# A change to a kernel

A Trainium2 kernel in Tile for eight cores. Each change is traced through the code before it is run; then its result is given, and at the end why.

## The inputs

From the reference program:

~~~python
kernel_name = 'mk_seq_postln_d1_jaxref_r4_96a1fb'
_drawn_inputs = setup_float32
def setup_float32(seed: int=0):
    np.random.seed(seed)
    _w = jnp.asarray
    def _L0_attn_setup():
        import jax, jax.numpy as jnp
        import numpy as np
        B, T, D, H = (4, 512, 256, 16)
        HD = D // H
        NEG = -np.finfo(np.float32).max
        key = jax.random.key(0)
        ks = jax.random.split(key, 9)
        s = 1.0 / np.sqrt(D)
        return {'x': jax.random.normal(ks[0], (B, T, D), jnp.float32), 'wq': jax.random.normal(ks[1], (D, D), jnp.float32) * s, 'bq': jax.random.normal(ks[2], (D,), jnp.float32) * 0.02, 'wk': jax.random.normal(ks[3], (D, D), jnp.float32) * s, 'bk': jax.random.normal(ks[4], (D,), jnp.float32) * 0.02, 'wv': jax.random.normal(ks[5], (D, D), jnp.float32) * s, 'bv': jax.random.normal(ks[6], (D,), jnp.float32) * 0.02, 'wo': jax.random.normal(ks[7], (D, D), jnp.float32) * s, 'bo': jax.random.normal(ks[8], (D,), jnp.float32) * 0.02}
    _L0_attn_in = _L0_attn_setup()
    def _L0_ffn_setup():
        import jax, jax.numpy as jnp
        import numpy as np
        D_MODEL = 256
        D_FF = 1024
        NUM_EXPERTS = 8
        B, N = (16, 256)
        key = jax.random.key(0)
        ks = jax.random.split(key, 7)
        s_in = 1.0 / np.sqrt(D_MODEL)
        s_ff = 1.0 / np.sqrt(D_FF)
        return {'x': jax.random.normal(ks[0], (B, N, D_MODEL), dtype=jnp.float32), 'Wr': jax.random.uniform(ks[1], (D_MODEL, NUM_EXPERTS), jnp.float32, -s_in, s_in), 'br': jax.random.uniform(ks[2], (NUM_EXPERTS,), jnp.float32, -s_in, s_in), 'W1': jax.random.uniform(ks[3], (NUM_EXPERTS, D_MODEL, D_FF), jnp.float32, -s_in, s_in), 'b1': jax.random.uniform(ks[4], (NUM_EXPERTS, D_FF), jnp.float32, -s_in, s_in), 'W2': jax.random.uniform(ks[5], (NUM_EXPERTS, D_FF, D_MODEL), jnp.float32, -s_ff, s_ff), 'b2': jax.random.uniform(ks[6], (NUM_EXPERTS, D_MODEL), jnp.float32, -s_ff, s_ff)}
    _L0_ffn_in = _L0_ffn_setup()
    _d = {'L0_attn_x': _L0_attn_in['x'], 'L0_attn_wq': _L0_attn_in['wq'], 'L0_attn_bq': _L0_attn_in['bq'], 'L0_attn_wk': _L0_attn_in['wk'], 'L0_attn_bk': _L0_attn_in['bk'], 'L0_attn_wv': _L0_attn_in['wv'], 'L0_attn_bv': _L0_attn_in['bv'], 'L0_attn_wo': _L0_attn_in['wo'], 'L0_attn_bo': _L0_attn_in['bo'], 'L0_ffn_Wr': _L0_ffn_in['Wr'], 'L0_ffn_br': _L0_ffn_in['br'], 'L0_ffn_W1': _L0_ffn_in['W1'], 'L0_ffn_b1': _L0_ffn_in['b1'], 'L0_ffn_W2': _L0_ffn_in['W2'], 'L0_ffn_b2': _L0_ffn_in['b2']}
    _x0 = _d['L0_attn_x']
    _d['L0_attn_x'] = jax.random.normal(jax.random.fold_in(jax.random.key(0), 1), (4, 1024, 256), dtype=_x0.dtype)
    del _x0
    return _d
def setup_float32(seed=0):
    import zlib
    import numpy as np
    out = dict(_drawn_inputs(seed))
    spreads = {}
    factors = {'L0_attn_bq': 8.0,
     'L0_attn_bk': 64.0,
     'L0_attn_bo': 2.962,
     'L0_ffn_b1': 4.001,
     'L0_ffn_b2': 3.171,
     'L0_attn_bv': 2.737}
    for name, (base, spread) in spreads.items():
        noise = np.random.default_rng([zlib.crc32(name.encode()), seed]).standard_normal(out[name].shape)
        drawn = base * np.exp(spread * noise) if base else spread * noise
        out[name] = jnp.asarray(drawn.astype(out[name].dtype))
    for name, factor in factors.items():
        out[name] = (out[name] * factor).astype(out[name].dtype)
    return out
def setup_inputs():
    return {k: jnp.asarray(v).astype(jnp.bfloat16) for k, v in setup_float32(0).items()}
~~~

## The kernel

This version passes the check below.

~~~python
import concourse.bass as bass
from concourse import mybir
from concourse.libnrt import get_dma_mask_from_physical, logical_to_physical_core_id, PhysicalAddress
from concourse.masks import make_identity
BF = mybir.dt.bfloat16
F32 = mybir.dt.float32
I32 = mybir.dt.int32
U32 = mybir.dt.uint32
ACT = mybir.ActivationFunctionType
ALU = mybir.AluOpType
ET = mybir.EngineType
EPS = 1e-5
GROUP = [list(range(8))]
def input_shard_spec():
    return {"L0_attn_x": (("core_a", "core_b"), None, None)}
def _route(arm, target):
    rp = logical_to_physical_core_id(target, arm.node_id_4)
    pa = PhysicalAddress.from_phys(rp, arm.node_id_4)
    return pa, get_dma_mask_from_physical(arm.pa.phys, rp)
def kernel(tc, ins, outs):
    nc = tc.nc
    out = outs[0]
    V, S, G, PE = nc.vector, nc.scalar, nc.gpsimd, nc.tensor
    x = ins["L0_attn_x"]
    with tc.sbuf_pool(name="sb", bufs=1) as sb, tc.sbuf_pool(name="wk", bufs=2) as wk, \
            tc.psum_pool(name="ps", bufs=1) as ps:
        xn = sb.tile([128, 8, 256], BF, name="xn")
        wq = sb.tile([128, 2, 256], BF, name="wq")
        wkk = sb.tile([128, 2, 256], BF, name="wkk")
        wv = sb.tile([128, 2, 256], BF, name="wv")
        wo = sb.tile([128, 2, 256], BF, name="wo")
        brow = sb.tile([6, 128], BF, name="brow")
        b1row = sb.tile([64, 128], BF, name="b1row")
        bo = sb.tile([1, 256], BF, name="bo")
        b2 = sb.tile([128, 8, 256], BF, name="b2")
        br = sb.tile([1, 8], BF, name="br")
        wr = sb.tile([128, 2, 8], BF, name="wr")
        xo = sb.tile([128, 4, 256], BF, name="xo")
        w1 = sb.tile([128, 8, 2, 1024], BF, name="w1")
        w2 = sb.tile([128, 8, 8, 256], BF, name="w2")
        xv = x[0].rearrange("(n p) d -> p n d", p=128)
        def wview(nm):
            return ins[nm].rearrange("(k p) f -> p k f", p=128)
        wz = sb.tile([128, 512], BF, name="wz")
        ident = sb.tile([128, 128], BF, name="ident")
        V.memset(ident[:], 0.0)
        V.memset(wz[:], 0.0)
        make_identity(nc, ident[:], nomemset=True)
        V.memset(b2[:], 0.0)
        nc.sync.dma_start(out=xn[:, 0:2], in_=xv[:, 0:2])
        S.dma_start(out=wq[:], in_=wview("L0_attn_wq"))
        nc.sync.dma_start(out=wkk[:], in_=wview("L0_attn_wk"))
        for i, nm in enumerate(("L0_attn_bq", "L0_attn_bk", "L0_attn_bv")):
            S.dma_start(out=brow[2 * i:2 * i + 2, :], in_=ins[nm].rearrange("(m p) -> m p", p=128))
        nc.sync.dma_start(out=xn[:, 2:4], in_=xv[:, 2:4])
        S.dma_start(out=wv[:], in_=wview("L0_attn_wv"))
        for t in range(2, 4):
            nc.sync.dma_start(out=xn[:, 2 * t:2 * t + 2], in_=xv[:, 2 * t:2 * t + 2])
        par_sp = nc.sync.partition_id() % 2
        nc.sync.dma_start(out=wo[:], in_=wview("L0_attn_wo"))
        nc.sync.dma_start(
            out=xo[:].rearrange("p n (o d) -> p n o d", o=1),
            in_=x[0].rearrange("(n p two) d -> p n two d", p=128, two=2)[:, :, bass.ds(par_sp, 1), :])
        nc.sync.dma_start(out=bo[:], in_=ins["L0_attn_bo"].rearrange("(o f) -> o f", o=1))
        nc.sync.dma_start(out=wr[:], in_=ins["L0_ffn_Wr"].rearrange("(k p) f -> p k f", p=128))
        nc.sync.dma_start(out=br[:], in_=ins["L0_ffn_br"].rearrange("(o f) -> o f", o=1))
        nc.sync.dma_start(out=b2[0:1], in_=ins["L0_ffn_b2"].rearrange("(o e) f -> o e f", o=1))
        nc.sync.dma_start(out=b1row[:], in_=ins["L0_ffn_b1"].rearrange("e (f p) -> (e f) p", p=128))
        for e in range(8):
            nc.sync.dma_start(out=w1[:, e], in_=ins["L0_ffn_W1"][e].rearrange("(k p) f -> p k f", p=128))
            nc.sync.dma_start(out=w2[:, e], in_=ins["L0_ffn_W2"][e].rearrange("(k p) f -> p k f", p=128))
        warm = sb.tile([1, 1], F32, name="warm")
        V.memset(warm[:], 0.0)
        S.activation(warm[:], warm[:], ACT.Exp)
        qmask = sb.tile([128, 2], F32, name="qmask")
        V.memset(qmask[:], 1.0)
        for a in range(4):
            G.affine_select(out=qmask[32 * a:32 * a + 32, 0:1], in_=qmask[32 * a:32 * a + 32, 0:1], pattern=[[0, 1]],
                            compare_op=ALU.is_ge, fill=0.0, base=15, channel_multiplier=-1)
            G.affine_select(out=qmask[32 * a:32 * a + 32, 1:2], in_=qmask[32 * a:32 * a + 32, 1:2], pattern=[[0, 1]],
                            compare_op=ALU.is_ge, fill=0.0, base=-16, channel_multiplier=1)
        m2 = sb.tile([128, 2, 64], BF, name="m2")
        V.memset(m2[:], 1.0)
        for c in range(2):
            G.affine_select(out=m2[0:64, c], in_=m2[0:64, c], pattern=[[1, 64]], compare_op=ALU.is_ge, fill=0.0,
                            base=0, channel_multiplier=-1)
            G.affine_select(out=m2[64:128, c], in_=m2[64:128, c], pattern=[[1, 64]], compare_op=ALU.is_ge, fill=0.0,
                            base=-(1 - c), channel_multiplier=-1)
        par_g = G.partition_id() % 2
        mask = sb.tile([128, 2, 64], BF, name="mask")
        for r in range(2):
            G.tensor_copy(mask[:, r:r + 1, :], m2[:, bass.ds(par_g, 1), :])
        ones = sb.tile([128, 1], BF, name="ones")
        V.memset(ones[:], 1.0)
        onesr = sb.tile([128, 128], BF, name="onesr")
        G.memset(onesr[:], 0.0)
        G.memset(onesr[0:1, :], 1.0)
        epst = sb.tile([128, 1], F32, name="epst")
        V.memset(epst[:], EPS)
        NP = 4
        pbuf = []
        for i in range(NP):
            pb = sb.tile([128, 2, 2, 1024], BF, name=f"pb{i}")
            V.memset(pb[:, :, :, 0:64], 0.0)
            pbuf.append(pb)
        va = []
        for t in range(4):
            v_ = sb.tile([128, 2, 16, 17], BF, name=f"va{t}")
            V.memset(v_[:, :, :, 16:17], 1.0)
            va.append(v_)
        rc = sb.tile([1, 8], F32, name="rc")
        V.memset(rc[:], 0.0)
        ev_t = [sb.tile([128, 8, 256], BF, name=f"every{t}") for t in range(4)]
        wrf = sb.tile([128, 2, 8], F32, name="wrf")
        brh = sb.tile([1, 8], F32, name="brh")
        def bank(k, dt=F32):
            n = 512 if dt == F32 else 1024
            return ps.tile([128, n], dt, name=f"bank{k}", tag=f"bank{k}{n}", bufs=1, offset=2048 * k)
        def mi(dt=F32):
            return bank(6, dt)
        def obank():
            return bank(7)
        scn = [0]
        def sct():
            k = scn[0] % 3
            scn[0] += 1
            return ps.tile([128, 2, 512], F32, name=f"sc{k}", tag=f"sc{k}", bufs=1, offset=4096 * k)
        wb = obank()
        for _ in range(5):
            PE.matmul(wb[:], lhsT=wz[:, 0:128], rhs=wz[:], start=True, stop=True)
        par_pe = PE.partition_id() % 2
        bcol = sb.tile([128, 6], F32, name="bcol")
        xT = [sb.tile([128, 2, 2, 2, 64], BF, name=f"xT{t}") for t in range(4)]
        kT = [sb.tile([128, 2, 256], BF, name=f"kT{t}") for t in range(4)]
        qT = [sb.tile([128, 2, 2, 128], BF, name=f"qT{t}") for t in range(4)]
        def ch_x(t, p, act=False):
            for kt in range(2):
                for b in range(2):
                    c = (kt * 2 + b) * 128
                    PE.transpose(p[:, c:c + 128], xn[:, 2 * t + b, kt * 128:kt * 128 + 128], ident[:])
            for kt in range(2):
                src = p[:, kt * 256:kt * 256 + 256].rearrange("p (b i two) -> p b two i", b=2, two=2)
                (S.copy if act else V.tensor_copy)(xT[t][:, kt], src)
        def ch_q(t, p, ms=(0, 1)):
            for m in ms:
                for kt in range(2):
                    PE.matmul(p[:, m * 128:m * 128 + 128], lhsT=wq[:, kt, m * 128:m * 128 + 128],
                              rhs=xT[t][:, kt, :, bass.ds(par_pe, 1), :].rearrange("p b o i -> p b (o i)"),
                              start=kt == 0, stop=kt == 1)
            for m in ms:
                V.scalar_tensor_tensor(
                    qT[t][:, m], p[:, m * 128:m * 128 + 128].unsqueeze(1).to_broadcast([128, 2, 128]), bcol[:, m:m + 1],
                    qmask[:].unsqueeze(2).to_broadcast([128, 2, 128]), op0=ALU.add, op1=ALU.mult)
        def ch_k(t, p, act=False, ms=(0, 1)):
            for m in ms:
                for kt in range(2):
                    PE.matmul(p[:, m * 256:m * 256 + 256], lhsT=wkk[:, kt, m * 128:m * 128 + 128],
                              rhs=xT[t][:, kt].rearrange("p b two i -> p (b two i)"), start=kt == 0, stop=kt == 1)
            if act:
                for m in ms:
                    S.activation(kT[t][:, m], p[:, m * 256:m * 256 + 256], ACT.Identity, bias=bcol[:, 2 + m:3 + m])
            else:
                V.tensor_tensor(kT[t][:], p[:, 0:512].rearrange("p (m k) -> p m k", m=2),
                                bcol[:, 2:4].unsqueeze(2).to_broadcast([128, 2, 256]), op=ALU.add)
        def ch_v(t, p):
            for b in range(2):
                for kt in range(2):
                    PE.matmul(p[:, b * 256:b * 256 + 256], lhsT=xT[t][:, kt, b].rearrange("p two i -> p (two i)"),
                              rhs=wv[:, kt], start=kt == 0, stop=kt == 1)
            V.tensor_copy(va[t][:, :, :, 0:16], p[:, 0:512].rearrange("p (b h d) -> p b h d", b=2, h=16))
        def s_piece(dst, t, u, g, s, k):
            m, rg = u // 2, 2 * (u % 2) + g
            rows = slice(32 * rg, 32 * rg + 32)
            q = qT[t][rows, m, s, 64:128] if k == 2 * t + 1 else qT[t][rows, m, s, 0:128]
            PE.matmul(dst, lhsT=kT[k // 2][rows, m, (k % 2) * 128:(k % 2) * 128 + 128], rhs=q, start=True, stop=True,
                      tile_position=(32 * rg, 0))
        def units(t):
            d = [2 * t + 1, 2 * t]
            rest = list(range(2 * t))
            if t == 0:
                return [[(0, d), (1, d)]]
            if t == 1:
                return [[(s, d + rest)] for s in range(2)]
            if t == 2:
                return [[(0, d), (1, d)], [(0, rest)], [(1, rest)]]
            return [[(0, d + rest[:2])], [(0, rest[2:])], [(1, d + rest[:2])], [(1, rest[2:])]]
        def poff(t, k):
            return 64 if k == 2 * t + 1 else 128 if k == 2 * t else 256 + 128 * k
        def unit(t, u, pb, un):
            sp = sct()
            col = 0
            segs = []
            for s, blks in un:
                c0 = col
                for k in blks:
                    w = 64 if k == 2 * t + 1 else 128
                    for g in range(2):
                        s_piece(sp[:, g, col:col + w], t, u, g, s, k)
                    col += w
                segs.append((s, col - c0, poff(t, blks[0])))
            s, w, o = segs[0]
            n = len(segs)
            if n == 2:
                S.activation(pb[:, :, :, o:o + w], sp[:, :, 0:2 * w].rearrange("p g (s w) -> p g s w", s=2),
                             ACT.Exp, scale=0.25)
            else:
                S.activation(pb[:, :, s, o:o + w], sp[:, :, 0:w], ACT.Exp, scale=0.25)
            if un[0][1][0] == 2 * t + 1:
                tgt = pb[:, :, s:s + n, 64:192]
                V.tensor_tensor(tgt, tgt, mask[:].rearrange("p a b -> p (a b)").unsqueeze(1).unsqueeze(1)
                                .to_broadcast([128, 2, n, 128]), op=ALU.mult)
        def pv(t, u, s, pb, o):
            for g in range(2):
                h = 8 * (u // 2) + 2 * (2 * (u % 2) + g) + s
                blks = [2 * t + 1, 2 * t] + list(range(2 * t))
                for i, k in enumerate(blks):
                    off = 0 if k == 2 * t + 1 else poff(t, k)
                    PE.matmul(o[:, h, :], lhsT=pb[:, g, s, off:off + 128], rhs=va[k // 2][:, k % 2, h, :],
                              start=i == 0, stop=i == len(blks) - 1)
        bop = sb.tile([128, 256], BF, name="bop")
        G.memset(bop[:], 0.0)
        bvb = sb.tile([128, 2], BF, name="bvb")
        x1 = [sb.tile([128, 256], BF, name=f"x1_{t}") for t in range(4)]
        x1T = sb.tile([128, 2, 512], BF, name="x1T")
        c012 = sb.tile([128, 2], F32, name="c012")
        c3 = sb.tile([128, 2], F32, name="c3")
        b1T = sb.tile([128, 64], F32, name="b1T")
        def rstd_dve(var):
            nv = wk.tile([128, 1], F32, name="nv")
            V.tensor_scalar(nv[:], var, scalar1=EPS, scalar2=-0.5, op0=ALU.add, op1=ALU.mult)
            ve = wk.tile([128, 1], F32, name="ve")
            V.tensor_scalar(ve[:], var, scalar1=EPS, scalar2=None, op0=ALU.add)
            y = wk.tile([128, 1], F32, name="y")
            V.tensor_scalar(y[:].bitcast(I32), ve[:].bitcast(I32), scalar1=-0.5, scalar2=float(0x5f3759df),
                            op0=ALU.mult, op1=ALU.add)
            a = wk.tile([128, 1], F32, name="a")
            for _ in range(3):
                V.scalar_tensor_tensor(a[:], y[:], nv[:], y[:], op0=ALU.mult, op1=ALU.mult)
                V.scalar_tensor_tensor(y[:], a[:], 1.5, y[:], op0=ALU.add, op1=ALU.mult)
            return y
        def rstd_act(var):
            sd = wk.tile([128, 1], F32, name="sd")
            S.activation(sd[:], var, ACT.Sqrt, bias=epst[:])
            y = wk.tile([128, 1], F32, name="yy")
            V.reciprocal(y[:], sd[:])
            return y
        def stats(y_ps):
            st = wk.tile([128, 6], F32, name="st")
            V.bn_stats(out=st[:], in_=y_ps)
            mv = wk.tile([128, 2], F32, name="mv")
            V.bn_aggr(out=mv[:], in_=st[:])
            return mv
        def scale_shift(dst, src, mv, r):
            V.tensor_scalar(dst, src, scalar1=mv[:, 0:1], scalar2=r[:], op0=ALU.subtract, op1=ALU.mult)
        def p_bo():
            p = mi()
            for kt in range(2):
                PE.matmul(p[0:1, 0:256], lhsT=bvb[:, kt:kt + 1], rhs=wo[:, kt], start=kt == 0, stop=False)
            PE.matmul(p[0:1, 0:256], lhsT=ones[0:1, :], rhs=bo[:], start=False, stop=True)
            V.tensor_copy(bop[0:1, :], p[0:1, 0:256])
        def p_b1():
            p = mi(BF)
            PE.transpose(p[:, 0:64], b1row[:], ident[0:64, 0:64])
            V.tensor_copy(b1T[:], p[:, 0:64])
        at_ = {}
        def p_norm(t, o):
            rec = wk.tile([128, 16], F32, name="rec")
            V.reciprocal(rec[:], o[:, :, 16])
            at = wk.tile([128, 16, 16], BF, name="at")
            V.tensor_tensor(at[:], o[:, :, 0:16], rec[:].unsqueeze(2).to_broadcast([128, 16, 16]), op=ALU.mult)
            at_[t] = at
        def p_at(t):
            p = mi(BF)
            at = at_[t]
            for kt in range(2):
                PE.transpose(p[:, kt * 128:kt * 128 + 128], at[:, 8 * kt:8 * kt + 8, :].rearrange("p h d -> p (h d)"),
                             ident[:])
            aT = wk.tile([128, 2, 128], BF, name="aT")
            V.tensor_copy(aT[:].rearrange("p a b -> p (a b)"), p[:, 0:256])
            at_[t] = aT
        def spin(k):
            w = bank(2)
            for _ in range(k):
                PE.matmul(w[:], lhsT=wz[:, 0:128], rhs=wz[:], start=True, stop=True)
        def p_y(t, last):
            y = mi()
            PE.matmul(y[:, 0:256], lhsT=ident[:], rhs=xo[:, t], start=True, stop=False)
            PE.matmul(y[:, 0:256], lhsT=onesr[:], rhs=bop[:], start=False, stop=False)
            for kt in range(2):
                PE.matmul(y[:, 0:256], lhsT=at_[t][:, kt], rhs=wo[:, kt], start=False, stop=kt == 1)
            if last:
                spin(4)
                mv = stats(y[:, 0:256])
                scale_shift(x1[t][:], y[:, 0:256], mv, rstd_act(mv[:, 1:2]))
            else:
                ys = wk.tile([128, 256], F32, name="ys")
                V.tensor_copy(ys[:], y[:, 0:256])
                mv = stats(ys[:])
                scale_shift(x1[t][:], ys[:], mv, rstd_dve(mv[:, 1:2]))
        def p_cx(t, last):
            p = mi()
            pb = p[:].bitcast(BF)
            for kt in range(2):
                PE.matmul(p[:, 256 + kt:257 + kt], lhsT=x1[t][:, kt * 128:kt * 128 + 128], rhs=ones[:], start=True, stop=True)
            if last:
                V.tensor_copy(c3[:], p[:, 256:258])
                p = bank(0, BF)
                pb = p[:]
            for kt in range(2):
                PE.transpose(pb[:, kt * 128:kt * 128 + 128], x1[t][:, kt * 128:kt * 128 + 128], ident[:])
            dst = x1T[:, :, t * 128:t * 128 + 128]
            src = pb[:, 0:256].rearrange("p (a b) -> p a b", a=2)
            if last:
                S.copy(dst, src)
                return
            V.tensor_copy(dst, src)
            if t == 0:
                V.tensor_copy(c012[:], p[:, 256:258])
            else:
                V.tensor_tensor(c012[:], c012[:], p[:, 256:258], op=ALU.add)
        def main(cc):
            cc.wait_entry_barrier(synchronizes=[rc[:]] + [e[:] for e in ev_t])
            with tc.manual_schedule(engines={ET.PE, ET.Activation}):
                attention()
            G.tensor_copy(wrf[:], wr[:])
            G.tensor_scalar(brh[:], br[:], scalar1=0.5, scalar2=None, op0=ALU.mult)
            router(cc)
        def attention():
            b0, b1, b2_, b3, b4, b5 = bank(0, BF), bank(1, BF), bank(2, BF), bank(3, BF), bank(4), bank(5)
            for kt, p in ((0, b0), (1, b1)):
                for b in range(2):
                    PE.transpose(p[:, b * 128:b * 128 + 128], xn[:, b, kt * 128:kt * 128 + 128], ident[:])
                src = p[:, 0:256].rearrange("p (b i two) -> p b two i", b=2, two=2)
                (S.copy if kt else V.tensor_copy)(xT[0][:, kt], src)
            PE.transpose(b2_[:, 0:6], brow[:], ident[0:6, 0:6])
            V.tensor_copy(bcol[:], b2_[:, 0:6])
            ch_x(1, b3, act=True)
            ch_q(0, b4, (0,))
            ch_k(0, b5, True, (0,))
            g6, g7 = mi(), obank()
            ch_q(0, g6, (1,))
            ch_k(0, g7, True, (1,))
            G.tensor_copy(bvb[:], bcol[:, 4:6])
            def extra(n):
                if n == 2:
                    ch_q(1, mi())
                    ch_k(1, obank())
                if n == 3:
                    ch_v(0, mi())
                    ch_v(1, obank())
            fill = {}
            def at(n, f):
                while n in fill:
                    n += 1
                fill[n] = f
            def chunk_at(t, steps):
                fs = (lambda: ch_x(t, mi(BF)), lambda: ch_q(t, mi()), lambda: ch_k(t, mi()), lambda: ch_v(t, mi()))
                for st, f in zip(steps, fs):
                    at(st, f)
            chunk_at(2, (5, 7, 8, 10))
            chunk_at(3, (13, 15, 17, 20))
            at(12, p_bo)
            at(36, p_b1)
            post_at = {0: (11, 14, 18), 1: (16, 19, 22), 2: (28, 30, 34)}
            for t, (a_, y_, c_) in post_at.items():
                at(a_, lambda t=t: p_at(t))
                at(y_, lambda t=t: p_y(t, False))
                at(c_, lambda t=t: p_cx(t, False))
            pvs = []
            n = q = 0
            for t in range(4):
                o = [None]
                for u in range(4):
                    pb = pbuf[q % NP]
                    q += 1
                    us = units(t)
                    for i, un in enumerate(us):
                        unit(t, u, pb, un)
                        extra(n)
                        done = {0: ((0, 1),), 1: ((0,), (1,)), 2: ((), (0,), (1,)), 3: ((), (0,), (), (1,))}[t][i]
                        for s in done:
                            pvs.append((n + 3, t, u, s, pb, o))
                        if n in fill:
                            fill.pop(n)()
                        while pvs and pvs[0][0] <= n:
                            run_pv(pvs.pop(0))
                        n += 1
            assert not fill, fill
            while pvs:
                run_pv(pvs.pop(0))
        def run_pv(item):
            _, t, u, s, pb, o = item
            if o[0] is None:
                o[0] = obank()
            ov = o[0][:, 0:272].rearrange("p (h d) -> p h d", h=16)
            pv(t, u, s, pb, ov)
            if u == 3 and s == 1:
                if t == 3:
                    sq = sb.tile([1, 1], F32, name="sq")
                    S.activation(sq[:], pb[0:1, 0, 1, 1023:1024], ACT.Sqrt)
                p_norm(t, ov)
                if t == 3:
                    spin(2)
                    p_at(3)
                    p_y(3, True)
                    p_cx(3, True)
        def router(cc):
            pr = bank(1)
            for i, c in enumerate((c012, c3)):
                for kt in range(2):
                    PE.matmul(pr[0:1, 0:8], lhsT=c[:, kt:kt + 1], rhs=wrf[:, kt], start=i + kt == 0, stop=i + kt == 2)
            sc = sb.tile([1, 8], F32, name="scr")
            V.scalar_tensor_tensor(sc[:], pr[0:1, 0:8], 1.0 / 1024.0, brh[:], op0=ALU.mult, op1=ALU.add)
            wp = bank(2)
            for _ in range(5):
                PE.matmul(wp[:], lhsT=ident[:], rhs=x1T[:, 0], start=True, stop=True)
            for arm in tc.SwitchCoreId([ET.Pool], n=128):
                pa, _ = _route(arm, arm.logical ^ 1)
                cc.remote_dma(rc[:], sc[:], remote_sem=cc.sems[4], pid=pa.pnc, routing_id=pa.rid, dma_engine_mask=0x1)
            cc.wait_inc(cc.sems[4], 1, acquire=[rc[:]])
            tot = sb.tile([1, 8], F32, name="tot")
            V.tensor_add(tot[:], sc[:], rc[:])
            mx = sb.tile([1, 8], F32, name="mx")
            ix = sb.tile([1, 8], U32, name="ix")
            V.max(mx[:], tot[:])
            V.max_index(ix[:], mx[:], tot[:])
            ev = nc.values_load(ix[0:1, 0:1], engines=[ET.PE, ET.Activation, ET.DVE], min_val=0, max_val=7,
                                skip_runtime_bounds_check_because="max_index over eight scores is in 0..7")
            with tc.manual_schedule(engines={ET.PE, ET.Activation, ET.DVE}):
                ffn(cc, ev)
        def ffn(cc, ev):
            b1v = b1T[:].rearrange("p (e f) -> p e f", e=8)
            hT = [sb.tile([128, 512], BF, name=f"hT{f}") for f in range(8)]
            for f in range(8):
                ph = bank(f % 4)
                for kt in range(2):
                    PE.matmul(ph[:], lhsT=w1[:, bass.ds(ev, 1), kt, f * 128:f * 128 + 128].rearrange("p o f -> p (o f)"),
                              rhs=x1T[:, kt], start=kt == 0, stop=kt == 1)
                if f % 2 == 0:
                    S.activation(hT[f][:], ph[:], ACT.Relu, bias=b1v[:, bass.ds(ev, 1), f])
                else:
                    V.tensor_scalar(hT[f][:], ph[:], scalar1=b1v[:, bass.ds(ev, 1), f], scalar2=0.0,
                                    op0=ALU.add, op1=ALU.max)
            ys = [bank(4 + t) for t in range(4)]
            pend = []
            def finish(t, yy, mv, sd):
                r = wk.tile([128, 1], F32, name="yy")
                V.reciprocal(r[:], sd[:])
                scale_shift(ev_t[t][:, 0], yy, mv, r)
            for t in range(4):
                yy = ys[t][:, 0:256]
                PE.matmul(yy, lhsT=ident[:], rhs=x1[t][:], start=True, stop=False)
                PE.matmul(yy, lhsT=onesr[:], rhs=b2[:, bass.ds(ev, 1), :].rearrange("p o f -> p (o f)"), start=False, stop=False)
            for t in range(4):
                yy = ys[t][:, 0:256]
                for f in range(8):
                    PE.matmul(yy, lhsT=hT[f][:, t * 128:t * 128 + 128],
                              rhs=w2[:, bass.ds(ev, 1), f, :].rearrange("p o f -> p (o f)"), start=False, stop=f == 7)
                mv = stats(yy)
                sd = wk.tile([128, 1], F32, name="sd")
                S.activation(sd[:], mv[:, 1:2], ACT.Sqrt, bias=epst[:])
                pend.append((t, yy, mv, sd))
                if t:
                    finish(*pend.pop(0))
            finish(*pend.pop(0))
            for arm in tc.SwitchCoreId([ET.Pool, ET.SP], n=128):
                me = arm.logical % 8
                root = arm.logical - me
                for t in range(4):
                    if me:
                        pa, mk = _route(arm, root)
                        cc.remote_dma(ev_t[t][:, me], ev_t[t][:, 0], remote_sem=cc.sems[t], pid=pa.pnc,
                                      routing_id=pa.rid, dma_engine_mask=mk)
                    else:
                        if t == 0:
                            cc.wait_entry_barrier(synchronizes=[])
                        tot_inc = 0
                        for r in range(1, 8):
                            rp = logical_to_physical_core_id(root + r, arm.node_id_4)
                            tot_inc += bin(get_dma_mask_from_physical(rp, arm.pa.phys)).count("1")
                        cc.wait_inc(cc.sems[t], tot_inc, acquire=[ev_t[t][:]])
                        nc.sync.dma_start(
                            out=out[:, 256 * t:256 * t + 256, :].rearrange("b (i two) d -> i b (two d)", two=2),
                            in_=ev_t[t][:].rearrange("p (b c) d -> p b (c d)", b=4))
        with tc.collective(replica_groups=GROUP, shared_outs=[rc[:]] + [e[:] for e in ev_t], sems=5) as cc:
            main(cc)
~~~

## The check

Each version is built for the chip and then run in the instruction-level simulator with its race detector on. The run must end, and the outputs must be finite and agree with the reference within bounds. A version can fail by a data race, a semaphore race, a deadlock, NaN or inf, wrong values, a read of memory that it has not written, or a refusal by the build. The simulator fills memory that was never written with NaN and refuses most reads of bytes that still belong to an earlier tile. Tile gives a tile its slot at its first write; tiles of one tag take their slots in the order in which the code first writes them, while other ready work may be reordered; a deadlock over slots is found when the kernel is built. The race detector takes semaphore waits and drains, with what follows from them, as order. Queue order serves between TensorE's matmuls and transposes, except in the row-tile case below; on another engine it does not order a compute instruction's write after an earlier compute instruction's read, whatever the distance. It also counts as data races, when nothing orders them, two engines on one PSUM bank and 32-partition quadrant, reads included; two matmuls from different row tiles of one tiling mode into one bank and quadrant; and two Pool instructions in which different Q7 cores both read or both write the same 16 partitions, the cores being counted from each operand's start partition. A wait on an engine's compute instruction covers its earlier compute instructions. Most reads of SBUF or PSUM bytes last written under another tensor's name are refused, padding included.

## Change 1, to the kernel above

~~~diff
--- before.py
+++ after.py
@@ -97,7 +97,7 @@
         G.memset(onesr[0:1, :], 1.0)
         epst = sb.tile([128, 1], F32, name="epst")
         V.memset(epst[:], EPS)
-        NP = 4
+        NP = 6
         pbuf = []
         for i in range(NP):
             pb = sb.tile([128, 2, 2, 1024], BF, name=f"pb{i}")
@@ -168,8 +168,7 @@
                     PE.matmul(p[:, b * 256:b * 256 + 256], lhsT=xT[t][:, kt, b].rearrange("p two i -> p (two i)"),
                               rhs=wv[:, kt], start=kt == 0, stop=kt == 1)
             V.tensor_copy(va[t][:, :, :, 0:16], p[:, 0:512].rearrange("p (b h d) -> p b h d", b=2, h=16))
-        def s_piece(dst, t, u, g, s, k):
-            m, rg = u // 2, 2 * (u % 2) + g
+        def s_piece(dst, t, m, rg, s, k):
             rows = slice(32 * rg, 32 * rg + 32)
             q = qT[t][rows, m, s, 64:128] if k == 2 * t + 1 else qT[t][rows, m, s, 0:128]
             PE.matmul(dst, lhsT=kT[k // 2][rows, m, (k % 2) * 128:(k % 2) * 128 + 128], rhs=q, start=True, stop=True,
@@ -186,37 +185,40 @@
             return [[(0, d + rest[:2])], [(0, rest[2:])], [(1, d + rest[:2])], [(1, rest[2:])]]
         def poff(t, k):
             return 64 if k == 2 * t + 1 else 128 if k == 2 * t else 256 + 128 * k
-        def unit(t, u, pb, un):
-            sp = sct()
+        def pair(t, m, pbs, un):
+            sps = [sct(), sct()]
             col = 0
             segs = []
             for s, blks in un:
                 c0 = col
                 for k in blks:
                     w = 64 if k == 2 * t + 1 else 128
-                    for g in range(2):
-                        s_piece(sp[:, g, col:col + w], t, u, g, s, k)
+                    for g in range(4):
+                        s_piece(sps[g // 2][:, g % 2, col:col + w], t, m, g, s, k)
                     col += w
                 segs.append((s, col - c0, poff(t, blks[0])))
             s, w, o = segs[0]
             n = len(segs)
-            if n == 2:
-                S.activation(pb[:, :, :, o:o + w], sp[:, :, 0:2 * w].rearrange("p g (s w) -> p g s w", s=2),
-                             ACT.Exp, scale=0.25)
-            else:
-                S.activation(pb[:, :, s, o:o + w], sp[:, :, 0:w], ACT.Exp, scale=0.25)
-            if un[0][1][0] == 2 * t + 1:
-                tgt = pb[:, :, s:s + n, 64:192]
-                V.tensor_tensor(tgt, tgt, mask[:].rearrange("p a b -> p (a b)").unsqueeze(1).unsqueeze(1)
-                                .to_broadcast([128, 2, n, 128]), op=ALU.mult)
-        def pv(t, u, s, pb, o):
-            for g in range(2):
-                h = 8 * (u // 2) + 2 * (2 * (u % 2) + g) + s
-                blks = [2 * t + 1, 2 * t] + list(range(2 * t))
-                for i, k in enumerate(blks):
-                    off = 0 if k == 2 * t + 1 else poff(t, k)
-                    PE.matmul(o[:, h, :], lhsT=pb[:, g, s, off:off + 128], rhs=va[k // 2][:, k % 2, h, :],
-                              start=i == 0, stop=i == len(blks) - 1)
+            for sp, pb in zip(sps, pbs):
+                if n == 2:
+                    S.activation(pb[:, :, :, o:o + w], sp[:, :, 0:2 * w].rearrange("p g (s w) -> p g s w", s=2),
+                                 ACT.Exp, scale=0.25)
+                else:
+                    S.activation(pb[:, :, s, o:o + w], sp[:, :, 0:w], ACT.Exp, scale=0.25)
+                if un[0][1][0] == 2 * t + 1:
+                    tgt = pb[:, :, s:s + n, 64:192]
+                    V.tensor_tensor(tgt, tgt, mask[:].rearrange("p a b -> p (a b)").unsqueeze(1).unsqueeze(1)
+                                    .to_broadcast([128, 2, n, 128]), op=ALU.mult)
+        def pv(t, m, un, pbs, o, first, end):
+            for i, pb in enumerate(pbs):
+                for g in range(2):
+                    for s, blks in un:
+                        h = 8 * m + 2 * (2 * i + g) + s
+                        for k in blks:
+                            off = 0 if k == 2 * t + 1 else poff(t, k)
+                            PE.matmul(o[:, h, :], lhsT=pb[:, g, s, off:off + 128], rhs=va[k // 2][:, k % 2, h, :],
+                                      start=first and i + g == 0 and (s, k) == (un[0][0], un[0][1][0]),
+                                      stop=end and i + g == 2 and (s, k) == (un[-1][0], un[-1][1][-1]))
         bop = sb.tile([128, 256], BF, name="bop")
         G.memset(bop[:], 0.0)
         bvb = sb.tile([128, 2], BF, name="bvb")
@@ -341,63 +343,54 @@
             ch_q(0, g6, (1,))
             ch_k(0, g7, True, (1,))
             G.tensor_copy(bvb[:], bcol[:, 4:6])
-            def extra(n):
-                if n == 2:
-                    ch_q(1, mi())
-                    ch_k(1, obank())
-                if n == 3:
-                    ch_v(0, mi())
-                    ch_v(1, obank())
-            fill = {}
-            def at(n, f):
-                while n in fill:
-                    n += 1
-                fill[n] = f
-            def chunk_at(t, steps):
-                fs = (lambda: ch_x(t, mi(BF)), lambda: ch_q(t, mi()), lambda: ch_k(t, mi()), lambda: ch_v(t, mi()))
-                for st, f in zip(steps, fs):
-                    at(st, f)
-            chunk_at(2, (5, 7, 8, 10))
-            chunk_at(3, (13, 15, 17, 20))
-            at(12, p_bo)
-            at(36, p_b1)
-            post_at = {0: (11, 14, 18), 1: (16, 19, 22), 2: (28, 30, 34)}
-            for t, (a_, y_, c_) in post_at.items():
-                at(a_, lambda t=t: p_at(t))
-                at(y_, lambda t=t: p_y(t, False))
-                at(c_, lambda t=t: p_cx(t, False))
-            pvs = []
-            n = q = 0
+            fill = {
+                1: [lambda: ch_q(1, mi()), lambda: ch_k(1, obank())],
+                2: [lambda: (ch_v(0, mi()), ch_v(1, obank()))],
+                3: [lambda: ch_x(2, mi(BF))],
+                4: [lambda: ch_q(2, mi()), lambda: ch_k(2, mi())],
+                5: [lambda: ch_v(2, mi())],
+                6: [p_bo, lambda: ch_x(3, mi(BF))],
+                7: [lambda: p_at(0), lambda: ch_q(3, mi())],
+                8: [lambda: p_y(0, False), lambda: ch_k(3, mi())],
+                9: [lambda: ch_v(3, mi())],
+                10: [lambda: p_at(1), lambda: p_cx(0, False)],
+                11: [lambda: p_y(1, False)],
+                13: [lambda: p_cx(1, False)],
+                14: [lambda: p_at(2)],
+                15: [lambda: p_y(2, False)],
+                17: [lambda: p_cx(2, False)],
+                18: [p_b1],
+            }
+            todo = []
+            n = 0
             for t in range(4):
                 o = [None]
-                for u in range(4):
-                    pb = pbuf[q % NP]
-                    q += 1
+                for m in range(2):
+                    pbs = [pbuf[(2 * (2 * t + m) + i) % NP] for i in range(2)]
                     us = units(t)
                     for i, un in enumerate(us):
-                        unit(t, u, pb, un)
-                        extra(n)
-                        done = {0: ((0, 1),), 1: ((0,), (1,)), 2: ((), (0,), (1,)), 3: ((), (0,), (), (1,))}[t][i]
-                        for s in done:
-                            pvs.append((n + 3, t, u, s, pb, o))
-                        if n in fill:
-                            fill.pop(n)()
-                        while pvs and pvs[0][0] <= n:
-                            run_pv(pvs.pop(0))
+                        pair(t, m, pbs, un)
+                        fs = fill.get(n, [])
+                        for f in fs[:1]:
+                            f()
+                        while todo and todo[0][0] <= n:
+                            run_pv(*todo.pop(0)[1:])
+                        for f in fs[1:]:
+                            f()
+                        todo.append((n + 2, t, m, un, pbs, o, m == 1 and i == len(us) - 1))
                         n += 1
-            assert not fill, fill
-            while pvs:
-                run_pv(pvs.pop(0))
-        def run_pv(item):
-            _, t, u, s, pb, o = item
-            if o[0] is None:
+            for item in todo:
+                run_pv(*item[1:])
+        def run_pv(t, m, un, pbs, o, end):
+            first = o[0] is None
+            if first:
                 o[0] = obank()
             ov = o[0][:, 0:272].rearrange("p (h d) -> p h d", h=16)
-            pv(t, u, s, pb, ov)
-            if u == 3 and s == 1:
+            pv(t, m, un, pbs, ov, first, end)
+            if end:
                 if t == 3:
                     sq = sb.tile([1, 1], F32, name="sq")
-                    S.activation(sq[:], pb[0:1, 0, 1, 1023:1024], ACT.Sqrt)
+                    S.activation(sq[:], pbs[1][0:1, 0, 1, 1023:1024], ACT.Sqrt)
                 p_norm(t, ov)
                 if t == 3:
                     spin(2)
~~~

### Trace

1. The hunks, in order.
 - `NP = 6`: two more 8 KiB `pb` tiles, `pb4` and `pb5`.
 - `s_piece` takes `m` and `rg` directly.
 - `pair` replaces `unit`: two `sct()` tiles per step, four row groups, two Exps, up to two mask multiplies.
 - `pv` works per unit, with one `start` and one `stop` per `o` tile (bank 7).
 - `attention` gets a fixed `fill` table (banks 6 and 7), a `todo` list with lag 2 and a new `pbuf` index.
 - `run_pv` takes separate arguments, and the `sq` read moves to `pbs[1]`.

2. Space. Each `pb` is 2·2·1024·2 = 8192 bytes per partition. The large items are `w1` and `w2` 65536, six `pb` 49152, `ev_t` 16384, `xT`/`kT`/`qT` 12288, `hT` 8192, `xn` 4096, four attention weights 4096, `b2` 4096, `va` 4352. These make 168192. `xo`, `x1`, `x1T` add 6144, and the small tiles with `wk` about 9200. The total is near 183500, against about 208 KiB (212992) usable by the Trainium skill's page on SBUF. It fits by well over 5 KiB.

3. Step numbering. `units` gives 1, 2, 3, 4 units for t = 0..3, twice each for m. So t=0 is n=0–1, t=1 is 2–5, t=2 is 6–11, t=3 is 12–19. The largest `fill` key is 18, so every entry runs.

4. Are projections ready before use?
 - t=1 starts at n=2; `ch_q(1)` and `ch_k(1)` are emitted at n=1.
 - t=2 starts at n=6; `ch_x(2)` is at 3, q and k at 4, v at 5.
 - t=3 starts at n=12; x is at 6, q at 7, k at 8, v at 9.
 - The first PV runs at n=2, after `fs[:1]` has emitted `ch_v(0)` and `ch_v(1)`.
 All writers precede their readers in the code, so Tile records true dependencies.

5. Score shapes. Widths per bank are 384 (t=0), 448 (t=1), 384 then 512 (t=2), 448 then 512 (t=3), all at most 512 fp32. The last write is `poff(3,2)` = 512 with width 512, ending at 1024, the edge of `pb`. With n == 2 both segments have w = 192, so the rearranged view matches.

6. Do row tiles share a bank? `sps[g // 2][:, g % 2, ...]` sends rg 0, 1 to the two banks of the first tile and rg 2, 3 to those of the second. Inside a step each row group has its own bank. Across steps the tags rotate: n=0 uses sc0, sc1; n=1 uses sc2, sc0; n=2 uses sc1, sc2. So bank 0 is written by rg 0 and then by rg 2, a different row tile, where queue order would not serve. The second tile on sc0 gets its slot only after the first tile's Exp has read it, and that Exp waited for the rg 1 matmuls, a wait that covers the earlier rg 0 ones. The order therefore runs PE, ACT, PE by semaphores.

7. Can the two tiles per step deadlock over three slots? PE at n=1 writes sc2, then needs sc0, which needs only the first Exp of n=0. That Exp depends on matmuls already emitted, and ACT's order is Exp(A), Exp(B). At n=2, sc1 needs Exp(B) of n=0, and sc2 needs Exp(A) of n=1. No edge points forward. At the start, sc0 and sc1 overlay `b0`–`b3`, whose readers precede the first Exp in ACT order or sit on DVE without depending on scores.

8. `pbuf` reuse. Pair number P = 2t+m uses buffers 2P and 2P+1 mod 6, so P+3 reuses P's. P=3 first writes at n=4; P=0's PV was emitted at n=2. P=4 writes at n=6, with P=1's PV at 3. P=5 writes at 9, with P=2's at 4 and 5. P=6 writes at 12, with P=3's at 6 and 7. P=7 writes at 16, with P=4's at 8–10. Each writer waits for earlier PE work, never later work. Columns 0:64 stay zero, since Exp starts at 64 at the lowest and the mask covers 64:192.

9. The single `start` is the riskiest edit. Sixteen heads occupy disjoint 17-column ranges of bank 7, and their partial sums are now open together. By the Trainium skill's PSUM page, `first_mm` clears the bits of the whole bank over the quadrants written, and a later matmul without it overwrites where the bit is clear and adds where it is set. Multiple starts would wipe open sums, but `start=first and i + g == 0 and (s, k) == (un[0][0], un[0][1][0])` is true once: i=0, g=0 and the first block. It is also the first matmul in loop order. Its output covers 128 partitions, so all four quadrants are cleared. Every other head's first block overwrites, and later blocks add.

10. Does anything else write bank 7 while `o` is open? `obank()` appears in `g7`, at n=1 and at n=2, plus in `run_pv`. At n=2 `ch_v(1, obank())` comes before the first `run_pv`, since that fill has one entry. From then on all fills use `mi()`, bank 6, so the bits in bank 7 stay as `pv` left them. The t=0 tile closes at n=3, t=1 spans 4–7, t=2 spans 8–13, and t=3 starts at 14 and ends after the loop. Each new `o` waits for the previous `p_norm`.

11. Coverage. `h = 8 * m + 2 * (2 * i + g) + s` ranges over 0..15, equal to the old formula with u = 2m+i. For t=2 the units are (0,d),(1,d), then rest for s=0, then for s=1; each k occurs once per s. For t=3 the pieces are d + rest[:2] and rest[2:]. `off` is 0 for the half-masked block and `poff` otherwise, matching what Exp wrote. `stop` falls at i=1, g=1 of the last unit's last block.

12. Post-processing. `p_norm(0)` is at n=3 and `p_at(0)` at 7; `p_bo` at 6 precedes `p_y(0)` at 8; `p_cx(0)` is at 10. `p_norm(1)` is at 7 and `p_at(1)` at 10, `p_y(1)` at 11, `p_cx(1)` at 13. `p_norm(2)` is at 13 and `p_at(2)` at 14, `p_y(2)` at 15, `p_cx(2)` at 17. `c012` is copied at t=0 and added to afterwards. The two `at` and `aT` slots are always released by emitted readers: `at(2)` at 13 needs `at(0)`, read at 7. At n=7 `p_at(0)` is emitted before `p_norm(1)`, which touches only `at_[1]`.

13. Bank 6. Each fill function evacuates its own `mi()` tile by DVE before the next one is first written, in manual PE order. None waits for a later bank 6 tile.

14. Tail. `todo` still holds n=18 and n=19 after the loop. The tuple sliced by `[1:]` gives six values, matching `run_pv`. `sq` reads `pbs[1]` at g=0, s=1, column 1023, written by the last s=1 Exp of t=3. `spin` uses bank 2, last in sc1 at n=18, and `bank(0, BF)` overlays sc0; both are released by their Exps.

15. Weighing. No race, slot cycle or uninitialised read was found. The riskiest new access is the accumulation of all heads under one `start`; the line quoted in step 9, with bank 7 left alone by `fill`, closes it. What remains is how strictly the simulator treats a non-start matmul on clear bits, which the written-bits rule covers. The forecast is a pass.

Verdict before the run: it passes the check (chance of passing: 88 in 100).

### Result

The version passed the check.

## Why change 1 passed

A near version deadlocked:

~~~text
concourse.bass_interp.DeadlockException: Deadlock detected!
Tile bank7_394 (needed by I-395, InstMatmult from kernel.py::168) is waiting for a slot of tag 'bank7512' of pool 'ps' (bufs=1); all of that tag's slots are held by bank7_377.
If the tiles on a line above must be live at the same time, raise bufs= for their tag or give some of them another tag.
If tiles on the same bytes must be live at the same time, give one of them other bytes, for example with offset= or a larger ring window.
Core 0, ins I-396, InstMatmult from kernel.py::168 deadlocked waiting for instruction I-395, InstMatmult from kernel.py::168 to start in instruction I-396
[cut]
~~~

From that version to this one:

~~~diff
--- before.py
+++ after.py
@@ -210,5 +210,5 @@
                     V.tensor_tensor(tgt, tgt, mask[:].rearrange("p a b -> p (a b)").unsqueeze(1).unsqueeze(1)
                                     .to_broadcast([128, 2, n, 128]), op=ALU.mult)
-        def pv(t, m, un, pbs, o):
+        def pv(t, m, un, pbs, o, first, end):
             for i, pb in enumerate(pbs):
                 for g in range(2):
@@ -218,5 +218,6 @@
                             off = 0 if k == 2 * t + 1 else poff(t, k)
                             PE.matmul(o[:, h, :], lhsT=pb[:, g, s, off:off + 128], rhs=va[k // 2][:, k % 2, h, :],
-                                      start=k == 2 * t + 1, stop=k == (2 * t - 1 if t else 0))
+                                      start=first and i + g == 0 and (s, k) == (un[0][0], un[0][1][0]),
+                                      stop=end and i + g == 2 and (s, k) == (un[-1][0], un[-1][1][-1]))
         bop = sb.tile([128, 256], BF, name="bop")
         G.memset(bop[:], 0.0)
@@ -345,5 +346,5 @@
             fill = {
                 1: [lambda: ch_q(1, mi()), lambda: ch_k(1, obank())],
-                2: [lambda: ch_v(0, mi()), lambda: ch_v(1, obank())],
+                2: [lambda: (ch_v(0, mi()), ch_v(1, obank()))],
                 3: [lambda: ch_x(2, mi(BF))],
                 4: [lambda: ch_q(2, mi()), lambda: ch_k(2, mi())],
@@ -382,8 +383,9 @@
                 run_pv(*item[1:])
         def run_pv(t, m, un, pbs, o, end):
-            if o[0] is None:
+            first = o[0] is None
+            if first:
                 o[0] = obank()
             ov = o[0][:, 0:272].rearrange("p (h d) -> p h d", h=16)
-            pv(t, m, un, pbs, ov)
+            pv(t, m, un, pbs, ov, first, end)
             if end:
                 if t == 3:
~~~

The easiest break was PE's fixed order at bank 7. `ch_v(1, obank())` and the t=0 output `o[0] = obank()` share one tag with `bufs=1`. The passing entry is `2: [lambda: (ch_v(0, mi()), ch_v(1, obank()))]`. Being one entry, it runs wholly under `fs[:1]`, before the first `run_pv`, so its bank 7 tile is evacuated into `va[1]` before `o` is first written.

The near version had two entries. The second ran under `fs[1:]`, after `run_pv` had opened `o` at n=2. That tile is released only after `p_norm(0)`, which needs the PVs of unit n=1, emitted at n=3, behind the waiting matmul on PE.

The message fits: `kernel.py::168` is `ch_v`'s matmul, `bank7_394` waits for tag `bank7512`, and `bank7_377` holds it. That is `o`, the bank 7 tile first written just before it in PE's order. The rule, from the check's description and the message: a tile gets its slot at its first write, and with one slot a held tile blocks the next.

The other risk is sixteen partial sums open in one bank. The Trainium skill's PSUM page says `first_mm` clears the bits of the whole bank over the quadrants written. `start=first and i + g == 0 and ...` is true once per `o`, so later heads overwrite, then add. The deadlock says nothing about that line; the pass supports it only in the simulator.

On a chip. No chip run of this version is shown, and a pass in the simulator leaves that open.

The trace in hindsight. The forecast was right. Step 10 decided it: `ch_v(1, obank())` "comes before the first `run_pv`, since that fill has one entry". It asked about writes to the bank rather than the slot wait, but rested on the same line. Step 9 covers the accumulation flags.

Step 10's list is incomplete: "`obank()` appears in `g7`, at n=1 and at n=2, plus in `run_pv`". `wb = obank()` also calls it, and `bank(4 + t)` in `ffn` reaches bank 7 at t=3. The first lies before attention and the second after it, so the conclusion holds.

The other counts recompute correctly, among them 168192 bytes, steps 0–19 and the `pbuf` reuse. The pass settles step 15's doubt about matmuls without `start` on clear bits, for the simulator.

To carry over. When filler work is reordered around an accumulation in a manually ordered TensorE stream, check that no tile of the accumulator's single-slot tag is first written between the accumulator's first write and the read that releases it.
